# A change to a kernel

A Trainium2 kernel in raw Bass. Each change is traced through the code before it is run; then its result is given, and at the end why.

## The inputs

From the reference program:

~~~python
kernel_name = 'mk_decoder_preln_d1_seqx_r8_1c11e7'
~~~

The reference program's inputs, by name, type and shape:

~~~text
x: float32 [16, 256, 128]
ctx_1024: float32 [16, 1601, 128]
L0_attn_Wqkv: float32 [8, 24]
L0_attn_bqkv: float32 [24]
L0_attn_Wr: float32 [128, 128]
L0_attn_br: float32 [128]
L0_xattn_W: float32 [128, 128]
L0_xattn_b: float32 [128]
L0_ffn_gate_w: float32 [8, 128]
L0_ffn_gate_bias: float32 [8]
L0_ffn_w1: float32 [8, 256, 128]
L0_ffn_w2: float32 [8, 128, 256]
L0_ffn_w3: float32 [8, 256, 128]
L0_ffn_sw1: float32 [256, 128]
L0_ffn_sw2: float32 [128, 256]
L0_ffn_sw3: float32 [256, 128]
~~~

## The kernel

This version passes the check below. Parts that the changes do not touch are left out, as marked.

~~~python
from contextlib import ExitStack
import struct
import numpy as np
import concourse.bass as bass
from concourse import mybir
ALU = mybir.AluOpType
ACT = mybir.ActivationFunctionType
AX = mybir.AxisListType
F32 = mybir.dt.float32
F32R = mybir.dt.float32r
BF16 = mybir.dt.bfloat16
I32 = mybir.dt.int32
P = 128
B, S, D = 16, 256, 128
T = S // P
NT = B * T
H = 16
HE = D // H
# ... lines 19 to 30 left out
E = 8
# ... lines 32 to 40 left out
TOPK = 2
WIDE = 3
ROW = D + 2
REGION = B * S + 3 * P
PAIRS = (B * S * TOPK // P + E) // 2
SLOTS = 2 * PAIRS
SPARE = SLOTS - B * S * TOPK // P
SORTED = E * REGION + SPARE * P
DUMP = TOPK * B * S
# ... lines 50 to 54 left out
C_ID, C_MASK, C_U, C_ONE, C_CNT, C_BV, C_BR, C_BIAS, C_GB, C_REG, C_SLOT, C_AT, C_TIE, C_K, C_END = 0, 128, 256, 384, 512, 544, 672, 800, 804, 812, 820, 892, 964, 1028, 1044
TWO_ONES = struct.unpack("f", struct.pack("HH", 0x3F80, 0x3F80))[0]
def decoder_kernel(nc, x, ctx, ctxT, consts, wq, wk, wv, wr, wx, gate, w13, w2, out):
    with ExitStack() as stack:
        def sb(name, shape, dt=F32):
            return stack.enter_context(nc.sbuf_tensor(name, shape, dt))
# ... lines 61 to 63 left out
        dq = nc.dram_tensor("q_parts", [HA, 3, P // HA, S], BF16).ap()
        dk = nc.dram_tensor("k_stack", [HA, 6, P // HA, S], BF16).ap()
        dsort = nc.dram_tensor("sorted_rows", [SORTED, ROW], F32).ap()
        dy = nc.dram_tensor("routed_out", [DUMP, D], F32).ap()
        cst = sb("cst", [P, C_END])
# ... lines 69 to 74 stand in the diff
        w13_raw = sb("w13_raw", [P, WS])
        w13_hi = sb("w13_hi", [P, NE, 2 * INTER], F32R)
        w13_lo = sb("w13_lo", [P, NE, 2 * INTER], F32R)
        w2_sb = sb("w2_sb", [P, NE, INTER // P, D])
        ident = cst[:, C_ID:C_ID + P]
        upper = cst[:, C_U:C_U + P]
        ones = cst[:, C_ONE:C_ONE + P]
        xall = sb("xall", [P, NT, D])
# ... lines 83 to 85 left out
        xn1, xn2 = sb("xn1", [P, T, D]), sb("xn2", [P, T, D])
        xb = sb("xb", [P, T, D])
# ... lines 88 to 97 left out
        mx = sb("mx", [P, T, H, 2])
# ... lines 99 to 104 left out
        sv = sb("sv", [P, T, D])
        emsv = [sb(f"emsv{n}", [P, T, D]) for n in range(2)]
# ... lines 107 to 110 left out
        num = sb("num", [P, T, D])
        on = sb("on", [P, T, D])
# ... lines 113 to 118 left out
        info = sb("info", [P, NB, D])
# ... lines 120 to 136 left out
        def after(eng, name, count):
            if count > 0:
                eng.wait_ge(s[name], count)
# ... lines 140 to 147 left out
        xn3 = sb("xn3", [P, T, D])
        tri_bf, ones_bf = sb("tri_bf", [P, P], BF16), sb("ones_bf", [P, P], BF16)
        logit, ex, biased = (sb(n, [P, T, E]) for n in ("logit", "ex", "biased"))
        above = sb("above", [P, T, E, E])
        order = sb("order", [P, T, E])
        lmax, esum, erec = (sb(n, [P, T]) for n in ("lmax", "esum", "erec"))
        wsum = sb("wsum", [P, T, TOPK])
        oh = sb("oh", [P, T, TOPK, E])
        oh_bf = sb("oh_bf", [P, T, E], BF16)
# ... lines 157 to 164 stand in the diff
        tiles_f, tiles_end = sb("tiles_f", [1, E]), sb("tiles_end", [1, E])
        past = parts[0:1].rearrange("p c z t -> p (c z t)").bitcast(F32)[:, 0:SLOTS * E].rearrange("p (n e) -> p n e", e=E)
        past_n = kst[0][0:1].rearrange("p g t -> p (g t)").bitcast(F32)[:, 0:SLOTS * E].rearrange("p (n e) -> p n e", e=E)
        slot_e, slot_b, slot_at = (sb(n, [1, SLOTS]) for n in ("slot_e", "slot_b", "slot_at"))
        expert_i, from_i = sb("expert_i", [1, SLOTS], I32), sb("from_i", [1, SLOTS], I32)
# ... lines 170 to 173 left out
        sorted_in = [infoT[:, n * GT * ROW:(n + 1) * GT * ROW].rearrange("p (t r) -> p t r", r=ROW) for n in range(3)]
        sorted_in += [info[:].rearrange("p m d -> p (m d)")[:, n * GT * ROW:(n + 1) * GT * ROW].rearrange("p (t r) -> p t r", r=ROW)
# ... lines 176 to 178 left out
        gated = [xprob[n][:, 0:GN].rearrange("p (t i) -> p t i", t=2) for n in range(2)]
        hid = [xprobT[n][:].rearrange("p m n -> p (m n)")[:, 0:GN].rearrange("p (t i) -> p t i", t=2) for n in range(2)]
        hidT = [oT[:].rearrange("p n t -> p (n t)")[:, n * GN:(n + 1) * GN] for n in range(2)]
        routed = [vaug[0][:].rearrange("p t h e -> p (t h e)")[:, n * D:(n + 1) * D] for n in range(8)]
        back = [t[:, 0:E, :].rearrange("p e n -> p (e n)").bitcast(F32).rearrange("p (t d) -> p t d", d=D) for t in (w13_hi, w13_lo)]
        UP_BANKS, X_BANK, H_BANK = (0, 2), 5, 6
        EARLY_BANKS = (5, 6)
        for n in ("ln3_stats", "ln3_aggr", "ln3_eps", "ln3_rstd", "xn3_done", "xn3T_ps", "xn3T_sb", "x3_hi_done", "x3_lo_done",
                  "lg_ps", "lg_sb", "route", "shifted", "ex_done", "weigh", "picked", "rank_ps", "rank_read", "row_x", "placed", "sent",
                  "tri_done", "mx_zero", "pad_done", "home_done", "spare_out", "filled_set", "final", "slots_done", "blank_out", "pad_at_done", "info0_in", "info1_in", "x3_copied",
                  "up_ps", "silu_done", "h_done", "y_ps", "shared_done",
                  "in0", "in1", "in2", "in3", "in4", "in5", "sx_ps", "sx_hi", "sx_lo", "sup_ps", "sgate_done", "shid_done", "sT_ps", "sT_sb",
                  "sy_ps", "sy_sb", "sum_done"):
            s[n] = sem(n)
        for n in range(NGR):
            s[f"home{n}"] = sem(f"home{n}_out")
            s[f"back{n}"] = sem(f"back{n}_in")
        def moe_pe(pe):
# ... lines 197 to 208 left out
            def shared_down(g):
                pe.wait_ge(s["h_done"], 2 * g + 2)
                if g == EARLY:
                    pe.wait_ge(s["sy_sb"], SLOTS)
                after(pe, "shared_done", g - 1)
                for t in range(GT):
                    for z in range(2):
                        mm = pe.matmul(ps[:, Y_BANKS[g % 2], t * D:(t + 1) * D], lhsT=h[g % 2][z][:, t * P:(t + 1) * P],
# ... lines 217 to 231 left out
            def early_down(g):
# ... lines 233 to 238 left out
                for t in range(GT):
                    for z in range(2):
                        mm = pe.matmul(ps[:, Y_BANKS[1], t * D:(t + 1) * D], lhsT=h[g % 2][z][:, t * P:(t + 1) * P],
# ... lines 242 to 251 left out
            def sorted_x(g):
# ... lines 253 to 255 left out
                for t in range(GT):
                    mm = pe.transpose(ps[:, X_BANK, t * P:(t + 1) * P], sorted_in[g % SB][:, t, 0:D], ident)
                mm.then_inc(s["sx_ps"], 1)
            def experts_of(q):
                for j in (2 * q, 2 * q + 1):
                    expert[j] = pe.value_load(expert_i[0:1, j:j + 1], min_val=0, max_val=E)
            def sorted_up(q):
# ... lines 263 to 267 left out
                for t in range(2):
                    of = bass.ds(expert[2 * q + t], 1)
# ... lines 270 to 282 left out
            def sorted_down(q):
# ... lines 284 to 286 left out
                for t in range(2):
                    of = bass.ds(expert[2 * q + t], 1)
                    for z in range(2):
                        mm = pe.matmul(ps[:, Y_BANKS[q % 2], t * D:(t + 1) * D], lhsT=hidT[q % 2][:, (2 * t + z) * P:(2 * t + z + 1) * P],
                                       rhs=w2_sb[:, of, z, :].rearrange("p o n -> p (o n)"), start=(z == 0), stop=(z == 1))
                mm.then_inc(s["sy_ps"], 1)
            def rest():
# ... lines 294 to 298 left out
                pe.wait_ge(s["rank_read"], 3 * B)
                pe.wait_ge(s["filled_set"], B + 1)
                pe.wait_ge(s["x3_done"], 4 * B)
                pe.wait_ge(s["slots_done"], 1)
# ... lines 303 to 319 left out
            return early_up, early_down, rest
        def moe_act(act):
# ... lines 322 to 329 left out
            def silu(g, z):
                act.wait_ge(s["up_ps"], 2 * g + z + 1)
                if g == 0:
                    act.wait_ge(s["pv_ps"], NG * B)
                else:
                    act.wait_ge(s["h_done"], 2 * g - 1 + z)
                act.activation(sil[z], ps[:, EARLY_BANKS[0] if g < EARLY else 2 * z, :], ACT.Silu).then_inc(s["silu_done"], 1)
            def shared(g0, g1):
                for g in range(g0, g1):
                    silu(g, 0)
                    silu(g, 1)
# ... lines 341 to 358 left out
            def sorted_y(q):
                act.wait_ge(s["sy_ps"], q + 1)
                for t in range(2):
                    j = 2 * q + t
                    if j >= 8:
                        act.wait_ge(s[f"home{j % 8}"], 16 * (j // 8))
                    act.activation(routed[j % 8], ps[:, Y_BANKS[q % 2], t * D:(t + 1) * D], ACT.Copy,
                                   scale=sorted_in[(q // 2) % SB][:, 2 * (q % 2) + t, D:D + 1]).then_inc(s["sy_sb"], 1)
            def rest():
# ... lines 368 to 380 left out
            return shared_hi, silu, rest
        def moe_dve(dve):
            def hidden(g, z):
# ... lines 384 to 387 left out
            def add_shared(g):
# ... lines 389 to 391 left out
            def add_back(g):
                xg = xall[:, GT * g:GT * g + GT, :]
                dve.wait_ge(s[f"back{g}"], 16 * TOPK)
                dve.wait_ge(s["shared_done"], g + 1)
                for k in range(TOPK):
                    if k:
                        dve.wait_ge(s["sum_done"], 2 * g + 1)
                    dve.tensor_tensor(xg, back[k][:, GT * g:GT * g + GT, :], xg, ALU.add).then_inc(s["sum_done"], 1)
# ... lines 400 to 407 stand in the diff
                final(1, dve.scalar_tensor_tensor(tiles_i[:], filled[0:1, :], float(P - 1), base, ALU.add, ALU.subtract))
                final(2, dve.tensor_scalar(tiles_i[:], tiles_i[:], 7, None, ALU.logical_shift_right))
                final(3, dve.tensor_copy(tiles_f[:], tiles_i[:]))
# ... lines 411 to 416 stand in the diff
                final(9, dve.scalar_tensor_tensor(slot_at[:], slot_e[:], float(REGION), at, ALU.mult, ALU.add))
                dve.scalar_tensor_tensor(from_i[:], slot_b[:], float(-P), slot_at[:], ALU.mult, ALU.add).then_inc(s["slots_done"], 1)
            def sorted_lo(g):
                dve.wait_ge(s["sx_hi"], g + 1)
                if g >= 2:
                    dve.wait_ge(s["sup_ps"], 2 * g - 2)
                dve.tensor_tensor(xT_lo[g % 2], ps[:, X_BANK, :], xT_hi[g % 2].bitcast(F32), ALU.subtract).then_inc(s["sx_lo"], 1)
# ... lines 424 to 429 left out
            def rest():
# ... lines 431 to 435 left out
                for g in range(EARLY, NGR):
                    for z in range(2):
                        hidden(g, z)
                    if g > EARLY:
                        add_shared(g - 1)
                    if g >= EARLY + 2:
                        add_back(2 * (g - EARLY - 2))
                        add_back(2 * (g - EARLY - 2) + 1)
# ... lines 444 to 450 stand in the diff
                pool.wait_ge(s["sy_sb"], j + 1)
                pool.indirect_dma_start(dy, bass.IndirectOffsetOnAxis(ap=sorted_in[g % SB][:, j % GT, D + 1:D + 2].bitcast(I32), axis=0),
                                        routed[j % 8], None, bounds_check=DUMP - 1, oob_is_err=False
                                        ).then_inc(s[f"home{j % 8}"], 16)
            def shared_lo(g):
# ... lines 456 to 458 left out
                pool.tensor_tensor(x3_lo[g % 2], x3T[:, g * GN:(g + 1) * GN], x3_hi[g % 2].bitcast(F32), ALU.subtract).then_inc(s["x3_lo_done"], 1)
            def rest():
                for j in range(SLOTS):
# ... lines 462 to 464 left out
            return shared_lo, rest
# ... lines 466 to 479 left out
        def _(sp):
            xt = x.rearrange("b (t p) d -> p (b t) d", p=P)
            sp.dma_start(xall[:, 0:2 * T, :], xt[:, 0:2 * T, :]).then_inc(s["x_first_in"], 16)
            sp.dma_start(cst[:], consts).then_inc(s["consts_in"], 16)
            for dst, src in ((wq_sb, wq), (wk_sb, wk), (wv_sb, wv), (wr_sb, wr), (wx_sb, wx), (gate_sb, gate)):
                sp.dma_start(dst[:], src).then_inc(s["weights_in"], 16)
            def later_inputs(i):
# ... lines 487 to 492 left out
                elif i == 3:
                    sp.wait_ge(s["pad_done"], 2)
                    sp.dma_start(dsort[E * REGION:SORTED, :].rearrange("(n p) r -> p n r", p=P),
                                 pad[:].unsqueeze(1).to_broadcast([P, SPARE, ROW])).then_inc(s["spare_out"], 16)
# ... lines 497 to 507 left out
            def load_info(b, hf):
                if live(b):
                    after(sp, "xpv_ps", 4 * b - 1 + hf)
                    if hf == 0:
                        sp.dma_start(info[:, 0:7, :], ctx_rows(b)[:, 0:7, :]).then_inc(s["info0_in"], 16)
                    else:
# ... lines 514 to 526 stand in the diff
                    after(sp, f"stack{a}_in", 64 * b)
                    sp.dma_start(dq[a].rearrange("c p t -> p c t"), parts[64 * a:64 * a + 64, :, 0, :]).then_inc(s[f"parts{a}_out"], 16)
                    for c, (s0, s1) in enumerate(((0, 3), (3, 5), (5, 6))):
                        sp.dma_start(dk[a, s0:s1].rearrange("c p t -> p c t"),
                                     parts[64 * a:64 * a + 64, c, 1, :].unsqueeze(1).to_broadcast([64, s1 - s0, S])
# ... lines 532 to 552 left out
            def step(i):
# ... lines 554 to 563 left out
                blank_tails(k)
# ... lines 565 to 592 left out
                load_stack(3, 1)
                later_inputs(2)
            def finish():
                load_info(B - 2, 0)
                load_infoT(B - 1)
# ... lines 598 to 604 stand in the diff
            finish()
            def rows_at(g):
                return [sp.value_load(from_i[0:1, n:n + 1], min_val=0, max_val=SORTED - P) for n in range(GT * g, GT * g + GT)]
            sp.wait_ge(s["slots_done"], 2)
            first = rows_at(0)
            sp.wait_ge(s["spare_out"], 16)
            sp.wait_ge(s["blank_out"], 16 * E)
            sp.wait_ge(s["sent"], 64 * B)
            sp.wait_ge(s["x3_done"], 4 * B)
            sp.wait_ge(s["xpv_ps"], 4 * B)
            sp.wait_ge(s["info_hi_done"], 3 * B)
            sp.wait_ge(s["info_lo_done"], 2 * B)
            for g in range(SLOTS // GT):
                at = rows_at(g) if g else first
                if g >= SB:
                    for n in range(GT * (g - SB), GT * (g - SB + 1)):
                        sp.wait_ge(s[f"home{n % 8}"], 16 * (n // 8 + 1))
                for t in range(GT):
                    sp.dma_start(sorted_in[g % SB][:, t, :], dsort[bass.ds(at[t], P), :]).then_inc(s[f"in{g % SB}"], 16)
            for n in range(8):
                sp.wait_ge(s[f"home{n}"], 16 * (SLOTS // 8))
            home_tiles = dy.rearrange("(k p t) d -> p k t d", k=TOPK, p=P)
            for g in range(NGR):
                for n in range(TOPK):
# ... lines 629 to 635 left out
        def _(pe):
# ... lines 637 to 643 left out
            early_up, early_down, moe_rest = moe_pe(pe)
# ... lines 645 to 681 left out
            def maxima_T(b):
# ... lines 683 to 685 left out
                if live(b - 4):
                    pe.wait_ge(s["rank_read"], 3 * (b - 4) + 1)
                    pe.wait_ge(s["filled_set"], b - 4 + 2)
# ... lines 689 to 711 left out
            def out_T(b, t):
                if not live(b):
                    return
                if t == 0:
                    pe.wait_ge(s["oT_sb"], 2 * b + 2)
                    pe.wait_ge(s["mT_sb"], min(b + 2, B))
                    if live(b - 3):
                        pe.wait_ge(s["rank_read"], 3 * (b - 3) + 1)
                        pe.wait_ge(s["filled_set"], b - 3 + 2)
# ... lines 721 to 738 left out
            def value_sums(b):
# ... lines 740 to 743 left out
                pe.matmul(ps[:, MISC, S:S + P], lhsT=upper, rhs=v0, start=True, stop=False)
                pe.matmul(ps[:, MISC, S:S + P], lhsT=ones, rhs=v1, start=False, stop=True)
                pe.matmul(ps[:, MISC, S + P:2 * S], lhsT=upper, rhs=v1, start=True, stop=True).then_inc(s["sv_ps"], 1)
            def norms_T(i):
# ... lines 748 to 755 left out
                elif live(l):
                    pe.wait_ge(s["q2_sb"], 2 * B)
                    pe.wait_ge(s["rank_read"], 3 * (l - 1) + 1)
                    pe.wait_ge(s["filled_set"], l - 1 + 2)
# ... lines 760 to 764 left out
                if live(l):
                    pe.wait_ge(s["xn3_done"], 2 * l + 2)
                    for t in range(T):
                        mm = pe.transpose(ps[:, MISC, S + t * P:S + (t + 1) * P], xn3[:, t, :], ident)
# ... lines 769 to 799 left out
            def gate_logits(i):
# ... lines 801 to 811 left out
                mm.then_inc(s["lg_ps"], 1)
            def xn2_T(i):
# ... lines 814 to 817 left out
                if live(l):
                    pe.wait_ge(s["lg_sb"], l + 1)
# ... lines 820 to 829 left out
            def ranks(i):
                j, l = i - 2, i - 4
                if not live(l):
                    return
                if live(j):
                    pe.wait_ge(s["q2_sb"], 2 * j + 2)
                else:
                    pe.wait_ge(s["lg_sb"], l + 1)
                pe.wait_ge(s["picked"], l + 1)
                if l == 0:
                    pe.wait_ge(s["tri_done"], 2)
                pe.matmul(ps[:, MISC, 0:2 * E], lhsT=tri_bf[:], rhs=oh_bf[:].rearrange("p t e -> p (t e)"),
                          start=True, stop=False, skip_group_check=True)
                pe.matmul(ps[:, MISC, E:3 * E].rearrange("p (c e) -> p c e", c=2), lhsT=ones_bf[:],
                          rhs=oh_bf[:, 0, :].unsqueeze(1).to_broadcast([P, 2, E]), start=False, stop=False, skip_group_check=True)
                pe.matmul(ps[:, MISC, 2 * E:3 * E], lhsT=ones_bf[:], rhs=oh_bf[:, 1, :],
                          start=False, stop=True, skip_group_check=True).then_inc(s["rank_ps"], 1)
            def cross_scores(k, u):
                if not live(k):
# ... lines 849 to 883 left out
            def cross_values(k, u):
# ... lines 885 to 887 left out
                if u == 0:
                    after(pe, "x3_done", 4 * k)
                    pe.wait_ge(s["info0_in"], 16 * k + 16)
                if u == 1:
                    pe.wait_ge(s["info1_in"], 32 * k + 32)
# ... lines 893 to 900 left out
            def step(i):
# ... lines 902 to 941 left out
                ranks(i)
# ... lines 943 to 1019 left out
            def finish():
# ... lines 1021 to 1056 left out
                ranks(B)
# ... lines 1058 to 1093 left out
                ranks(B + 1)
# ... lines 1095 to 1106 left out
                cross_values(B - 1, 3)
                ranks(B + 2)
                early_up(1, 1)
                early_down(0)
                early_up(2, 0)
# ... lines 1112 to 1119 stand in the diff
                early_down(3)
            begin()
            for i in STEPS:
                step(i)
            finish()
            moe_rest()
        @block.scalar
        def _(act):
            act.wait_ge(s["consts_in"], 16)
            act.copy(ident_bf[:], ident).then_inc(s["const_done"], 1)
            act.copy(mask_bf[:], cst[:, C_MASK:C_MASK + P].unsqueeze(1).to_broadcast([P, NG, P])).then_inc(s["const_done"], 1)
            shared_hi, silu, moe_rest = moe_act(act)
# ... lines 1132 to 1144 left out
            def normalised3(b):
                if live(b):
                    after(act, "xn3T_ps", b)
                    after(act, "row_x", 2 * b)
                    normalised(b, rstd3, xn3, "ln3_rstd", "xn3_done")
            def cross_exp(k, u):
# ... lines 1151 to 1156 left out
                act.activation(xprob[hf][:, 0:HW[hf]], flat(0, HW[hf]), ACT.Exp, bias=xmax[:, u:u + 1],
# ... lines 1158 to 1182 left out
            def query_key(b):
                if live(b):
                    act.wait_ge(s["qk_ps"], b + 1)
                    after(act, "split_sub", 2 * b)
                    for z in range(2):
                        act.activation(qk[:, z, :], ps[:, MISC, z * S:(z + 1) * S], ACT.Identity,
                                       bias=cst[:, C_BIAS + z:C_BIAS + z + 1]).then_inc(s["qk_sb"], 1)
# ... lines 1190 to 1199 left out
            def write_second_parts():
                act.wait_ge(s["split_sub"], 2)
                act.dma_start(dq[1].rearrange("c p t -> p c t"), parts[64:P, :, 0, :]).then_inc(s["parts1_out"], 16)
                for c, (s0, s1) in enumerate(((0, 3), (3, 5), (5, 6))):
                    act.dma_start(dk[1, s0:s1].rearrange("c p t -> p c t"),
                                  parts[64:P, c, 1, :].unsqueeze(1).to_broadcast([64, s1 - s0, S])).then_inc(s["parts1_out"], 16)
# ... lines 1206 to 1228 left out
            def cross_query(j):
                if live(j):
                    act.wait_ge(s["q2_ps"], j + 1)
                    for dst in (q2_hi, q2):
                        act.activation(dst[:], ps[:, MISC, 0:S], ACT.Identity, bias=cst[:, C_BIAS + 2:C_BIAS + 3]).then_inc(s["q2_sb"], 1)
            def gate_logits(l):
                if live(l):
                    act.wait_ge(s["lg_ps"], l + 1)
                    after(act, "ex_done", 2 * l)
                    act.copy(logit[:].rearrange("p t e -> p (t e)"), ps[:, MISC, 0:T * E]).then_inc(s["lg_sb"], 1)
            def gate_exp(l):
                if live(l):
                    act.wait_ge(s["shifted"], l + 1)
                    after(act, "weigh", 3 * l)
# ... lines 1243 to 1248 stand in the diff
                    after(act, "emsv_done", b)
                    act.activation(em[:], negm[:], ACT.Exp, scale=SCALE).then_inc(s["em_done"], 1)
            def maxima_T(b):
                if live(b):
                    act.wait_ge(s["mT_ps"], b + 1)
# ... lines 1254 to 1267 left out
            def scales(k):
                if live(k):
                    act.wait_ge(s["xdiff_done"], k + 1)
                    act.activation(xc[:], xdiff[:], ACT.Exp).then_inc(s["xc_done"], 1)
            def p_exp(b, v):
# ... lines 1273 to 1278 left out
                act.activation(prob[n % 2][:, kind * 512:(kind + 1) * 512], ps[:, gamma_bank_of(b, v), :], ACT.Exp, scale=SCALE).then_inc(s["p_exp"], 1)
# ... lines 1280 to 1402 left out
            def finish():
# ... lines 1404 to 1443 left out
                silu(0, 0)
# ... lines 1445 to 1450 left out
                silu(0, 1)
# ... lines 1452 to 1468 left out
                gate_exp(B - 2)
                scales(B - 1)
                cross_copy(B - 1, 3, 0)
                silu(1, 0)
# ... lines 1473 to 1483 stand in the diff
                silu(3, 1)
                shared_hi(5)
            begin()
            for i in STEPS:
                step(i)
            finish()
            moe_rest()
        @block.vector
        def _(dve):
            dve.wait_ge(s["consts_in"], 16)
            dve.tensor_tensor(tri_bf[:], ones, upper, ALU.subtract).then_inc(s["tri_done"], 1)
            dve.tensor_copy(ones_bf[:], ones).then_inc(s["tri_done"], 1)
# ... lines 1496 to 1502 stand in the diff
                    for t in range(T):
                        dve.bn_stats(stt[:, t, :], xall[:, 2 * b + t, :]).then_inc(s[stats], 1)
                    dve.wait_ge(s[stats], 2 * b + 2)
                    after(dve, eps, 2 * b)
# ... lines 1507 to 1522 left out
            def first_rest(c):
                dve.wait_ge(s["split_cast"], c + 1)
                if c == 0:
                    dve.tensor_tensor(qk_r[:], qk[:], parts[:, 0], ALU.subtract).then_inc(s["split_sub"], 1)
                else:
                    dve.tensor_tensor(parts[:, 2], qk_r[:], parts[:, 1], ALU.subtract).then_inc(s["split_sub"], 1)
            def alpha_max(b, u):
# ... lines 1530 to 1534 left out
                if kind == 0:
                    dve.tensor_reduce(mx[:, 0, 4 * n:4 * n + 4, 0], bank.rearrange("p (c n) -> p c n", c=4), AX.X, ALU.max
                                      ).then_inc(s["alpha_max"], 1)
                else:
                    h = 4 * n + 2 * (kind - 1)
                    dve.tensor_reduce(mx[:, 1, h:h + 2, 0], bank.rearrange("p (c n) -> p c n", c=2), AX.X, ALU.max).then_inc(s["alpha_max"], 1)
            def negative_maxima(b):
# ... lines 1542 to 1545 left out
                dve.tensor_reduce(negm[:], mx[:], AX.X, ALU.max, negate=True).then_inc(s["negm_done"], 1)
# ... lines 1547 to 1549 left out
                dve.tensor_reduce(mq[:, :, :, 0, :], m.unsqueeze(4), AX.X, ALU.max).then_inc(s["msplit_step"], 1)
                dve.wait_ge(s["msplit_step"], 4 * b + 1)
                dve.tensor_tensor(r, m, mq[:, :, :, 0, :], ALU.subtract).then_inc(s["msplit_step"], 1)
                dve.wait_ge(s["msplit_step"], 4 * b + 2)
                dve.tensor_reduce(mq[:, :, :, 1, :], r.unsqueeze(4), AX.X, ALU.max).then_inc(s["msplit_step"], 1)
                dve.wait_ge(s["msplit_step"], 4 * b + 3)
                dve.tensor_tensor(mq[:, :, :, 2, :], r, mq[:, :, :, 1, :], ALU.subtract).then_inc(s["msplit_step"], 1)
            def value_heads(b):
                if live(b):
# ... lines 1559 to 1561 left out
                    dve.tensor_tensor(vaug[b % 2][:, :, :, 0:HE], ps[:, MISC, 0:S].rearrange("p (t h e) -> p t h e", t=T, e=HE),
                                      cst[:, C_BV:C_BV + D].rearrange("p (h e) -> p h e", e=HE).unsqueeze(1).to_broadcast([P, T, H, HE]),
# ... lines 1564 to 1577 left out
            def cross_add(k):
# ... lines 1579 to 1582 left out
                for hf in range(2):
                    if hf:
                        dve.wait_ge(s["x3_done"], 4 * k + 2)
                    for t in range(T):
                        u = 2 * t + hf
                        dve.scalar_tensor_tensor(xall[:, 2 * k + t:2 * k + t + 1, :], ps[:, V_BANK, u * P:(u + 1) * P].unsqueeze(1),
# ... lines 1589 to 1616 left out
            def query_low(j):
                if live(j):
                    dve.wait_ge(s["q2_sb"], 2 * j + 2)
                    dve.tensor_tensor(q2_lo[:], q2[:], q2_hi[:].bitcast(F32), ALU.subtract).then_inc(s["q2_lo_done"], 1)
            def route(l, n, ins):
                ins.then_inc(s["route"], 1)
                dve.wait_ge(s["route"], 7 * l + n)
            def by_choice(v):
                return v[:].unsqueeze(2).to_broadcast([P, T, TOPK, E])
            def gate_shift(l):
                if live(l):
                    dve.wait_ge(s["lg_sb"], l + 1)
                    after(dve, "ex_done", 2 * l)
                    dve.tensor_reduce(lmax[:], logit[:], AX.X, ALU.max, negate=True).then_inc(s["shifted"], 1)
            def choices(l):
                if not live(l):
                    return
                dve.wait_ge(s["ex_done"], 2 * l + 2)
                route(l, 1, dve.reciprocal(erec[:], esum[:]))
                for t in range(T):
                    dve.scalar_tensor_tensor(biased[:, t, :], ex[:, t, :], erec[:, t:t + 1], cst[:, C_GB:C_GB + E], ALU.mult, ALU.add
                                             ).then_inc(s["route"], 1)
                dve.wait_ge(s["route"], 7 * l + 3)
                route(l, 4, dve.tensor_tensor(above[:], biased[:].unsqueeze(2).to_broadcast([P, T, E, E]),
                                              biased[:].unsqueeze(3).to_broadcast([P, T, E, E]), ALU.subtract))
                route(l, 5, dve.tensor_tensor(above[:], above[:], cst[:, C_TIE:C_TIE + E * E].rearrange("p (e f) -> p e f", f=E)
                                              .unsqueeze(1).to_broadcast([P, T, E, E]), ALU.is_gt))
                route(l, 6, dve.tensor_reduce(order[:], above[:], AX.X, ALU.add))
                after(dve, "rank_ps", l)
                dve.tensor_scalar(oh_bf[:], order[:], TOPK - 0.5, None, ALU.is_lt).then_inc(s["picked"], 1)
                route(l, 7, dve.tensor_tensor(oh[:], order[:].unsqueeze(2).to_broadcast([P, T, TOPK, E]),
                                              cst[:, C_K:C_K + TOPK * E].rearrange("p (k e) -> p k e", e=E).unsqueeze(1)
                                              .to_broadcast([P, T, TOPK, E]), ALU.is_equal))
# ... lines 1650 to 1658 stand in the diff
                    return
                dve.wait_ge(s["rank_ps"], l + 1)
                dve.wait_ge(s["filled_set"], l + 1)
                dve.tensor_tensor(rank[:], ps[:, MISC, 0:T * E].rearrange("p (t e) -> p t e", t=T),
# ... lines 1663 to 1676 stand in the diff
                gate_shift(l)
                heads_out(g, 0)
                alpha_max(i, 8)
                cross_max(k, 3)
                alpha_max(i, 9)
                cross_min(k)
                choices(l)
# ... lines 1684 to 1687 left out
                places(l)
# ... lines 1689 to 1786 left out
            def finish():
# ... lines 1788 to 1791 left out
                choices(B - 4)
# ... lines 1793 to 1795 left out
                places(B - 4)
# ... lines 1797 to 1809 left out
                hidden(0, 0)
                hidden(0, 1)
# ... lines 1812 to 1817 left out
                choices(B - 3)
                places(B - 3)
# ... lines 1820 to 1823 left out
                choices(B - 2)
                cross_rec(B - 1)
                hidden(1, 0)
                cross_add(B - 1)
                statistics3(B - 1)
                hidden(1, 1)
# ... lines 1830 to 1840 stand in the diff
                hidden(3, 1)
                add_shared(3)
            begin()
            for i in STEPS:
                step(i)
            finish()
            moe_rest()
        @block.gpsimd
        def _(pool):
            pool.memset(minus_half[:], -0.5).then_inc(s["minus_half_done"], 1)
# ... lines 1851 to 1855 left out
            pool.memset(pad[:], 0.0).then_inc(s["pad_done"], 1)
            pool.wait_ge(s["pad_done"], 1)
            pool.iota(pad[:, D + 1:D + 2].bitcast(I32), pattern=[[0, 1]], base=NOWHERE, channel_multiplier=0).then_inc(s["pad_done"], 1)
            pool.iota(home[:].rearrange("p k t -> p (k t)"), pattern=[[B * S, TOPK], [1, NT]], base=0, channel_multiplier=NT
                      ).then_inc(s["home_done"], 1)
            shared_lo, moe_rest = moe_pool(pool)
            def inverse_deviation(b, mvt, r, aggr, eps, rs, used):
                if live(b):
# ... lines 1864 to 1868 left out
                    pool.tensor_tensor(r[:, 1, :], r[:, 0, :], minus_half[:, 0:T], ALU.pow).then_inc(s[rs], 1)
# ... lines 1870 to 1878 left out
            def normal_heads(j):
                if live(j):
# ... lines 1881 to 1883 left out
                    pool.tensor_tensor(on[:].rearrange("p t (h e) -> p (t h) e", e=HE), num[:].rearrange("p t (h e) -> p (t h) e", e=HE),
                                       rden[:].rearrange("p t h -> p (t h)").unsqueeze(2).to_broadcast([P, T * H, HE]), ALU.mult
                                       ).then_inc(s["on_done"], 1)
            def split_rest(b, c):
                if live(b):
                    pool.wait_ge(s["split_cast"], 2 * b + c + 1)
                    if c == 0:
                        pool.tensor_tensor(qk_r[:], qk[:], parts[:, 0], ALU.subtract).then_inc(s["split_sub"], 1)
                    else:
                        pool.tensor_tensor(parts[:, 2], qk_r[:], parts[:, 1], ALU.subtract).then_inc(s["split_sub"], 1)
            def weights_lo(b):
                if live(b):
                    pool.wait_ge(s["w13_hi_done"], b + 1)
                    cols = slice(b * WS, (b + 1) * WS)
                    pool.tensor_tensor(w13_lo[:].rearrange("p e n -> p (e n)")[:, cols], w13_raw[:],
                                       w13_hi[:].rearrange("p e n -> p (e n)").bitcast(F32)[:, cols], ALU.subtract
                                       ).then_inc(s["w13_lo_done"], 1)
            def masked_sums(b):
                if live(b):
# ... lines 1903 to 1905 left out
                    pool.tensor_tensor(emc[b % 2][:].rearrange("p t h -> p (t h)"), em[:].rearrange("p t h -> p (t h)"),
                                       cst[:, C_CNT:C_CNT + T * H], ALU.mult).then_inc(s["emc_done"], 1)
                    pool.wait_ge(s["sv_sb"], b + 1)
                    pool.tensor_tensor(emsv[b % 2][:].rearrange("p t (h e) -> p (t h) e", e=HE), sv[:].rearrange("p t (h e) -> p (t h) e", e=HE),
                                       em[:].rearrange("p t h -> p (t h)").unsqueeze(2).to_broadcast([P, T * H, HE]), ALU.mult
                                       ).then_inc(s["emsv_done"], 1)
            def cross_diff(k):
                if live(k):
                    pool.wait_ge(s["xmin_done"], k + 1)
                    n2 = xmax[:].rearrange("p (t f) -> p t f", f=2)
                    pool.tensor_tensor(xdiff[:].rearrange("p (t f) -> p t f", f=2), xmin[:].unsqueeze(2).to_broadcast([P, T, 2]), n2,
                                       ALU.subtract).then_inc(s["xdiff_done"], 1)
# ... lines 1918 to 1924 left out
            def cross_weight(k):
                if live(k):
                    pool.wait_ge(s["xrec_done"], k + 1)
                    pool.tensor_tensor(xw[:].rearrange("p (t f) -> p t f", f=2), xc[:].rearrange("p (t f) -> p t f", f=2),
                                       xrec[:].unsqueeze(2).to_broadcast([P, T, 2]), ALU.mult).then_inc(s["xw_done"], 1)
            def info_low(j, part):
                if live(j):
                    cols = (slice(0, H0), slice(H0, MF3))[part]
                    pool.wait_ge(s["info_hi_done"], 3 * j + part + 1)
                    pool.tensor_tensor(info_lo[:, cols], infoT[:, cols], info_hi[:, cols].bitcast(F32), ALU.subtract
                                       ).then_inc(s["info_lo_done"], 1)
            def masked(b, v):
# ... lines 1937 to 1940 left out
                w = prob[n % 2][:, kind * 512:(kind + 1) * 512]
                w = w.rearrange("p (c q) -> p c q", c=2)[:, :, 0:P] if kind < 2 else w.rearrange("p (c q) -> p c q", c=4)
                pool.affine_select(out=w, in_=w, compare_op=ALU.is_gt, fill=0.0, base=0,
                                   pattern=[[0, 4 if kind == 2 else 2], [1, P]], channel_multiplier=-1).then_inc(s["p_masked"], 1)
            def row_inputs(l):
# ... lines 1946 to 1967 stand in the diff
                    after(pool, "x2_done", j)
                    if j == 0:
                        pool.wait_ge(s["x_first_in"], 16)
                    if j == 2 or j == 4:
                        pool.wait_ge(s["x_in"], 8 * j)
                    pool.tensor_tensor(xb[:], xall[:, 2 * j:2 * j + T, :],
                                       cst[:, C_BR:C_BR + D].unsqueeze(1).to_broadcast([P, T, D]), ALU.add).then_inc(s["xb_done"], 1)
# ... lines 1975 to 2108 left out
            moe_rest()
def constants(bv, br, bq, bk, bx, gate_bias):
# ... lines 2111 to 2118 left out
    c[:, C_BV:C_BV + D] = bv
    c[:, C_BR:C_BR + D] = br
# ... lines 2121 to 2123 left out
    c[:, C_K:C_K + TOPK * E] = np.repeat(np.arange(TOPK), E)
    c[:, C_REG:C_REG + E] = np.arange(E) * REGION
    c[:, C_SLOT:C_SLOT + SLOTS] = np.arange(SLOTS)
    c[:, C_AT:C_AT + SLOTS] = np.arange(SLOTS) * P
    return c
def kernel(**inputs):
# ... lines 2130 to 2148 left out
    arrays = {
        "x": a["x"], "ctx": a["ctx_1024"], "ctxT": a["ctx_1024"][:, columns].transpose(0, 2, 1), "consts": consts,
        "wq": wq, "wk": wk, "wv": wv, "wr": a["L0_attn_Wr"], "wx": a["L0_xattn_W"].T, "gate": a["L0_ffn_gate_w"].T,
        "w13": np.concatenate([w1, w3], axis=1).reshape(B, WS, P).transpose(0, 2, 1),
        "w2": w2.reshape(NE, D, INTER // P, P).transpose(3, 0, 2, 1),
# ... lines 2154 to 2157 left out
    out = nc.dram_tensor("out", (B, S, D), F32, kind="ExternalOutput").ap()
# ... lines 2159 to 2161 left out
~~~

## The check

Each version is built for the chip and then run in the instruction-level simulator with its race detector on. The run must end, and the outputs must be finite and agree with the reference within bounds. A version can fail by a data race, a semaphore race, a deadlock, NaN or inf, wrong values, a read of memory that it has not written, or a refusal by the build. The simulator fills memory that was never written with NaN and refuses most reads of bytes that still belong to an earlier tile.

## Change 1, to the kernel above

~~~diff
--- before.py
+++ after.py
@@ -69,6 +69,7 @@
         ident_bf = sb("ident_bf", [P, P], BF16)
         mask_bf = sb("mask_bf", [P, NG, P], BF16)
         minus_half = sb("minus_half", [P, 2 * T])
+        idle = sb("idle", [P, 1])
         wq_sb, wk_sb, wv_sb = sb("wq_sb", [P, P]), sb("wk_sb", [P, P]), sb("wv_sb", [P, P])
         wr_sb, wx_sb = sb("wr_sb", [P, P]), sb("wx_sb", [P, P])
         gate_sb = sb("gate_sb", [P, E])
@@ -157,8 +158,8 @@
         ohw, ohr = sb("ohw", [P, T, TOPK, E]), sb("ohr", [P, T, TOPK, E])
         rank = sb("rank", [P, T, E])
         filled = sb("filled", [P, E])
-        place_f, place = sb("place_f", [P, T, TOPK]), sb("place", [P, T, TOPK], I32)
-        row = sb("row", [P, TOPK, T, ROW])
+        place_f, place = sb("place_f", [P, T, TOPK]), [sb(f"place{n}", [P, T, TOPK], I32) for n in range(2)]
+        row = [sb(f"row{n}", [P, TOPK, T, ROW]) for n in range(2)]
         home = sb("home", [P, TOPK, NT], I32)
         pad = sb("pad", [P, ROW])
         tiles_i, pad_at = sb("tiles_i", [1, E], I32), sb("pad_at", [1, E], I32)
@@ -400,8 +401,8 @@
             def final(n, ins):
                 ins.then_inc(s["final"], 1)
                 dve.wait_ge(s["final"], n)
-            def slots():
-                base, at = cst[0:1, C_REG:C_REG + E], cst[0:1, C_AT:C_AT + SLOTS]
+            def slot_marks():
+                base = cst[0:1, C_REG:C_REG + E]
                 number = cst[0:1, C_SLOT:C_SLOT + SLOTS].unsqueeze(2).to_broadcast([1, SLOTS, E])
                 dve.wait_ge(s["filled_set"], B + 1)
                 dve.wait_ge(s["p_exp"], 12 * B)
@@ -411,6 +412,8 @@
                 final(4, dve.tensor_tensor_scan(tiles_end[:], cst[0:1, C_ONE:C_ONE + E], tiles_f[:], 0.0, ALU.mult, ALU.add))
                 final(5, dve.tensor_tensor(past, number, tiles_end[:].unsqueeze(1).to_broadcast([1, SLOTS, E]), ALU.is_ge))
                 final(6, dve.tensor_tensor(past_n, past, tiles_f[:].unsqueeze(1).to_broadcast([1, SLOTS, E]), ALU.mult))
+            def slots():
+                at = cst[0:1, C_AT:C_AT + SLOTS]
                 final(7, dve.tensor_reduce(slot_e[:], past, AX.X, ALU.add))
                 final(8, dve.tensor_reduce(slot_b[:], past_n, AX.X, ALU.add))
                 dve.tensor_copy(expert_i[:], slot_e[:]).then_inc(s["slots_done"], 1)
@@ -444,7 +447,7 @@
                 add_shared(NGR - 1)
                 for g in range(2 * (NGR - EARLY - 2), NGR):
                     add_back(g)
-            return hidden, add_shared, slots, rest
+            return hidden, add_shared, slot_marks, slots, rest
         def moe_pool(pool):
             def sorted_home(j):
                 g = j // GT
@@ -514,13 +517,12 @@
                         sp.dma_start(info[:, 7:MB, :], ctx_rows(b)[:, 7:MB, :]).then_inc(s["info1_in"], 16)
                         sp.dma_start(info[0:MR, MB, :], ctx[b, MF:M, :]).then_inc(s["info1_in"], 16)
             def blank_tails(l):
-                if l == B - 2:
+                if l == B - 1:
                     sp.wait_ge(s["pad_at_done"], 1)
                     sp.wait_ge(s["pad_done"], 2)
                     for e in range(E):
-                        at = sp.value_load(pad_at[0:1, e:e + 1], min_val=0, max_val=E * REGION - 3 * P)
-                        sp.dma_start(dsort[bass.ds(at, 3 * P), :].rearrange("(n p) r -> p n r", p=P),
-                                     pad[:].unsqueeze(1).to_broadcast([P, 3, ROW])).then_inc(s["blank_out"], 16)
+                        at = sp.value_load(pad_at[0:1, e:e + 1], min_val=0, max_val=E * REGION - P)
+                        sp.dma_start(dsort[bass.ds(at, P), :], pad[:]).then_inc(s["blank_out"], 16)
             def write_parts(b, a):
                 if live(b):
                     sp.wait_ge(s["split_sub"], 2 * b + 2)
@@ -598,7 +600,7 @@
                 load_info(B - 2, 1)
                 load_info(B - 1, 0)
                 load_info(B - 1, 1)
-                blank_tails(B - 2)
+                blank_tails(B - 1)
             begin()
             for i in STEPS:
                 step(i)
@@ -1112,8 +1114,8 @@
                 norms_T(B + 3)
                 gate_logits(B + 3)
                 early_down(1)
+                ranks(B + 3)
                 early_up(2, 1)
-                ranks(B + 3)
                 early_down(2)
                 early_up(3, 0)
                 early_up(3, 1)
@@ -1243,6 +1245,8 @@
                     for t in range(T):
                         act.activation(ex[:, t, :], logit[:, t, :], ACT.Exp, bias=lmax[:, t:t + 1], accum_out=esum[:, t:t + 1]
                                        ).then_inc(s["ex_done"], 1)
+            def exp_again():
+                act.activation(idle[:], minus_half[:, 0:1], ACT.Exp)
             def maxima_exp(b):
                 if live(b):
                     act.wait_ge(s["negm_done"], b + 1)
@@ -1473,11 +1477,12 @@
                 cross_copy(B - 1, 3, 1)
                 silu(1, 1)
                 shared_hi(3)
+                exp_again()
                 normalised3(B - 1)
                 norms_T(B + 3)
-                silu(2, 0)
                 gate_logits(B - 1)
                 gate_exp(B - 1)
+                silu(2, 0)
                 silu(2, 1)
                 shared_hi(4)
                 silu(3, 0)
@@ -1496,7 +1501,7 @@
             dve.memset(mx[:], 0.0).then_inc(s["mx_zero"], 1)
             dve.wait_ge(s["mx_zero"], 1)
             dve.tensor_copy(filled[:], cst[:, C_REG:C_REG + E]).then_inc(s["filled_set"], 1)
-            hidden, add_shared, slots, moe_rest = moe_dve(dve)
+            hidden, add_shared, slot_marks, slots, moe_rest = moe_dve(dve)
             def statistics(b, stt, mvt, stats, aggr, eps):
                 if live(b):
                     after(dve, aggr, 2 * b)
@@ -1650,9 +1655,9 @@
                 dve.tensor_tensor(ohw[:], oh[:], by_choice(ex), ALU.mult).then_inc(s["weigh"], 1)
                 dve.wait_ge(s["weigh"], 3 * l + 1)
                 dve.tensor_reduce(wsum[:], ohw[:], AX.X, ALU.add).then_inc(s["weigh"], 1)
-                after(dve, "sent", 64 * l)
+                after(dve, "sent", 64 * (l - 1))
                 dve.wait_ge(s["weigh"], 3 * l + 2)
-                dve.tensor_tensor(row[:, :, :, D].rearrange("p k t -> p t k"), wsum[:],
+                dve.tensor_tensor(row[l % 2][:, :, :, D].rearrange("p k t -> p t k"), wsum[:],
                                   erec[:].unsqueeze(2).to_broadcast([P, T, TOPK]), ALU.mult).then_inc(s["weigh"], 1)
             def places(l):
                 if not live(l):
@@ -1663,14 +1668,14 @@
                                   filled[:].unsqueeze(1).to_broadcast([P, T, E]), ALU.add).then_inc(s["rank_read"], 1)
                 dve.wait_ge(s["rank_read"], 3 * l + 1)
                 dve.tensor_tensor(filled[:], filled[:], ps[:, MISC, T * E:(T + 1) * E], ALU.add).then_inc(s["filled_set"], 1)
-                if l == B - 2:
-                    dve.wait_ge(s["filled_set"], B)
+                if l == B - 1:
+                    dve.wait_ge(s["filled_set"], B + 1)
                     dve.tensor_copy(pad_at[:], filled[0:1, :]).then_inc(s["pad_at_done"], 1)
                 dve.tensor_tensor(ohr[:], oh[:], by_choice(rank), ALU.mult).then_inc(s["rank_read"], 1)
                 dve.wait_ge(s["rank_read"], 3 * l + 2)
                 dve.tensor_reduce(place_f[:], ohr[:], AX.X, ALU.add).then_inc(s["rank_read"], 1)
                 dve.wait_ge(s["rank_read"], 3 * l + 3)
-                dve.tensor_copy(place[:], place_f[:]).then_inc(s["placed"], 1)
+                dve.tensor_copy(place[l % 2][:], place_f[:]).then_inc(s["placed"], 1)
             def step(i):
                 f, g, j, k, l = i + 1, i - 1, i - 2, i - 3, i - 4
                 alpha_max(i, 7)
@@ -1830,11 +1835,12 @@
                 places(B - 2)
                 add_shared(0)
                 gate_shift(B - 1)
+                choices(B - 1)
                 hidden(2, 0)
+                places(B - 1)
                 add_shared(1)
-                choices(B - 1)
+                slot_marks()
                 hidden(2, 1)
-                places(B - 1)
                 slots()
                 hidden(3, 0)
                 add_shared(2)
@@ -1946,22 +1952,20 @@
                 if not live(l):
                     return
                 pool.wait_ge(s["xn3_done"], 2 * l + 2)
-                after(pool, "sent", 64 * l)
+                after(pool, "sent", 64 * (l - 1))
                 if l == 0:
                     pool.wait_ge(s["home_done"], 1)
-                pool.tensor_copy(row[:, :, :, 0:D], xn3[:].unsqueeze(1).to_broadcast([P, TOPK, T, D])).then_inc(s["row_x"], 1)
-                pool.tensor_copy(row[:, :, :, D + 1].bitcast(I32), home[:, :, 2 * l:2 * l + T]).then_inc(s["row_x"], 1)
+                pool.tensor_copy(row[l % 2][:, :, :, 0:D], xn3[:].unsqueeze(1).to_broadcast([P, TOPK, T, D])).then_inc(s["row_x"], 1)
+                pool.tensor_copy(row[l % 2][:, :, :, D + 1].bitcast(I32), home[:, :, 2 * l:2 * l + T]).then_inc(s["row_x"], 1)
             def send_rows(l):
                 if not live(l):
                     return
                 pool.wait_ge(s["placed"], l + 1)
                 pool.wait_ge(s["row_x"], 2 * l + 2)
                 pool.wait_ge(s["weigh"], 3 * l + 3)
-                if l == B - 1:
-                    pool.wait_ge(s["blank_out"], 16 * E)
                 for t in range(T):
                     for c in range(TOPK):
-                        pool.indirect_dma_start(dsort, bass.IndirectOffsetOnAxis(ap=place[:, t, c:c + 1], axis=0), row[:, c, t, :], None,
+                        pool.indirect_dma_start(dsort, bass.IndirectOffsetOnAxis(ap=place[l % 2][:, t, c:c + 1], axis=0), row[l % 2][:, c, t, :], None,
                                                 bounds_check=SORTED - 1, oob_is_err=False).then_inc(s["sent"], 16)
             def residual(j):
                 if live(j):
~~~

### Trace

1. Hunks, in order.
 - `idle` [P,1] is added in SBUF.
 - `place` and `row` become two buffers each, indexed `l % 2`.
 - `slots()` is split into `slot_marks()` (final 1 to 6) and `slots()` (final 7 to 9), and the `moe_dve` return changes with it.
 - `blank_tails` fires at `B - 1` instead of `B - 2` and writes P rows per expert instead of 3P. Its call in `finish` follows.
 - On PE, `ranks(B + 3)` moves ahead of `early_up(2, 1)`.
 - On ACT, `exp_again()` is new, and `silu(2, 0)` moves after the last gate.
 - On DVE, `choices`/`places`/`slot_marks` move; the `sent` wait in the weights becomes `64 * (l - 1)`; `pad_at` is taken at `B - 1`.
 - On Pool, the `sent` wait becomes `64 * (l - 1)`; rows and places use `l % 2`; the `blank_out` wait in `send_rows` goes away.

2. `idle`: is its input written first? `exp_again` reads `minus_half[:, 0:1]`, which `pool.memset(minus_half[:], -0.5)` fills at the start of the Pool program. Pool's `pow` uses `minus_half` for every reciprocal deviation, and ACT's `normalised3` takes `"ln3_rstd"` for earlier batches before this point. ACT is therefore after the memset. Nothing reads `idle`. Exp of an SBUF column into an SBUF column is legal on ScalarE. The growth is one row copy of 2*2*130*4 = 2080 bytes, 16 bytes of place, and a small column; the whole total cannot be formed from the printed lines.

3. The split of `slots`. `base` and `number` are used in final 1 and 5, both in `slot_marks`; `at` is used in final 9, in `slots`. The `final` counts still run 1 to 9 in order, with a wait after each. `past` lies over `parts` and `past_n` over `kst[0]`. Is either still in use now that the writes come earlier? `dve.wait_ge(s["p_exp"], 12 * B)` stays in front of them, so the last self-attention scores, which needed the stacked keys and the parts stored to DRAM, are finished. `final(1)` reads `filled` after `filled_set` reaches B + 1, which `places(B - 1)` supplies just before. This closes.

4. Deadlock in the new tail order.
 - PE runs `norms_T(B+3)`, `gate_logits(B+3)`, `early_down(1)`, `ranks(B+3)`, `early_up(2,1)`.
 - ACT runs `gate_logits(B-1)`, `gate_exp(B-1)`, `silu(2,0)`.
 - DVE runs `gate_shift(B-1)`, `choices(B-1)`, `hidden(2,0)`, `places(B-1)`, `add_shared(1)`, `slot_marks`, `hidden(2,1)`.

 PE's logits feed ACT's copy, which feeds `gate_shift`; that feeds `gate_exp` and then `choices`, which raises `picked` to 16 for `ranks`. `hidden(2,0)` needs `silu(2,0)`, whose inputs come from `early_up(2,0)`, earlier on PE. `places(B-1)` needs `rank_ps` 16, which PE issues before any `early_up(2,1)`. `early_down(1)` uses the result of `hidden(1,1)`, and `add_shared(0)` precedes `gate_shift`. No cycle appears in the printed part.

5. `blank_tails(B - 1)`. `pad_at` is copied after `filled_set >= B + 1`: one initial increment plus 16. Each expert's blank starts at its final count, so 128 rows reach past the end of the last partly filled tile. A fill can be at most 4096 rows of a 4480-row region, so the blank ends by row 4224 and stays inside the region. Do the blanks collide with the batch 15 rows, now that the `blank_out` wait is gone? Every place of batch 15 is below the final `filled` of its expert, so the rows are disjoint. SP waits for `blank_out` 128 and `sent` 1024 before any read. The `step` call with k = i - 3 does not need to reach 15, because `finish` calls it. This closes.

6. Row buffers: who reuses `row[l % 2]`, and behind what? Writers are Pool, `after(pool, "sent", 64 * (l - 1))`, and DVE, `after(dve, "sent", 64 * (l - 1))`. The last reader of the same buffer is the four indirect DMAs of batch l - 2. Each batch adds 4 * 16 = 64.
 - l = 0 and 1: no wait, fresh buffers.
 - l = 2: wait for 64, meant as all of batch 0.
 - l = 8: wait for 448, meant as batches 0 to 6.
 - l = 15: wait for 896, meant as batches 0 to 13.

 By count alone the target is right.

7. Can other increments meet that wait? At l = 2, `send_rows(1)` has been issued too, so up to 128 may arrive. `send_rows(1)` waits only for `placed` 2, `row_x` 4 and `weigh` 6. Behind these, `row_inputs(1)` and `choices(1)` both call `after(..., "sent", 0)`, which emits no wait. Nothing printed therefore makes batch 0's DMAs complete before batch 1's are issued. Eight DMAs can be in flight on `sent`; the value 64 may be three DMAs of batch 0 plus 16 increments from batch 1.

8. Does a shared Pool queue order them? The Trainium skill's page on DMA says each of 16 engines posts its own +1, that nothing orders DMAs across those engines, and that two in-flight DMAs sharing one semaphore can meet a wait before the earlier one has landed. It asks for one semaphore per in-flight slot. That closes the escape by queue order in the negative.

9. The same holds in the middle. At l = 8, batch 7 was issued after `row_inputs(7)` saw 384, which was meant for batches 0 to 5. Batch 6 may still be open, and its missing increments can be made up by batch 7's. Before the change the wait for `64 * l` drained everything issued before the next send, so the count had one meaning. The consequence is a write of `row[0]` or `place[0]` while an indirect DMA of batch l - 2 still reads it. `place[l % 2]` has no wait of its own and leans on the same one through DVE order.

10. Is a hidden `sent` wait possible? The Pool step body is left out, so an extra wait there cannot be excluded; the printed functions hold none that drains batch l - 1 before batch l goes out. In the rest of the kernel, pieces that are in flight together have separate semaphores: `in{g % SB}`, `home{j % 8}`, `info0_in` beside `info1_in`.

11. Weighing. The tail reorder, the blanks and the aliases close. The remaining fault is the single `sent` semaphore, now carrying two batches in flight with a wait for only the older. In the steps the sends lie a whole step apart, so values would probably come out right; a detector that judges order rather than timing should object at the wait in `row_inputs(2)` or `choices(2)`, the first with two batches outstanding. The dependent overwrite of `row[0]` would be a data race, but the ambiguous wait comes before it. The forecast is a semaphore race, with a pass possible if the simulator takes DMAs of one queue as ordered.

Verdict before the run: it fails with a semaphore race (chance of passing: 32 in 100).

### Result

The version failed with a semaphore race.

~~~text
SemaphoreRace: DVE (I-12914) waits for semaphore $204 sent >= 64, which can be met by Pool (I-15058) (incremented it to 16), Pool (I-15061) (incremented it to 32), Pool (I-15064) (incremented it to 48), Pool (I-15067) (incremented it to 64) and also by Pool (I-15158) (incremented it to 80), Pool (I-15161) (incremented it to 96), Pool (I-15164) (incremented it to 112), Pool (I-15167) (incremented it to 128): on hardware the wait may pass after either.
~~~

## Trying a fix

Step 7 found it: DVE I-12914 is the wait of `choices(2)` for `sent` 64, I-15058 to I-15067 are batch 0's four sends, I-15158 to I-15167 batch 1's. `send_rows` must order each batch behind its predecessor's completion.

~~~diff
--- before.py
+++ after.py
@@ -1964,4 +1964,5 @@
                 pool.wait_ge(s["row_x"], 2 * l + 2)
                 pool.wait_ge(s["weigh"], 3 * l + 3)
+                after(pool, "sent", 64 * l)
                 for t in range(T):
                     for c in range(TOPK):
~~~

Batch l - 1 is now issued only after `sent` reaches 64 * (l - 1), so its increments come after all those that both waits for that count need. The two buffers still let batch l be filled while batch l - 1 is in flight. No semaphore or memory is added, and the new wait depends only on DMAs already issued, so no cycle arises. What remains is a fault hidden behind this one, in the moved tail or the unordered blanks, whose rows are disjoint from batch 15's. Chance of passing: 88 in 100.

The patched version passed the check.

The pass confirms that, once each batch is sent only after its predecessor has landed, the reuse waits are sound in the simulator (the patched version was not run on a chip). It cures the fault but adds more order than needed: two batches' sends no longer overlap, though filling still does. "`send_rows` must order" is too strong: a semaphore per buffer, used at both reuse waits and in SP's final wait, would also serve by the rule.

## Why change 1 failed

The rule is the skill page on DMA, as in step 8: with two DMAs in flight on one semaphore, a wait can pass early. Before the change, `64 * l` in `row_inputs` and `choices` drained every earlier batch, and `send_rows(l)` came behind it through `row_x` and `weigh`.

The fault could show on a chip: the page reports such early passes on trn2, and rows could be overwritten while being sent (not run).

The trace in hindsight. The forecast was right. Steps 7 and 8 decided it, and the message names the DVE wait of the two that step 11 offered.

Step 10 is false in "pieces that are in flight together have separate semaphores": the eight `blank_out` DMAs share one, as do the two `info1_in` DMAs of a batch. `blank_out` is awaited only at its full `16 * E` = 128.

Step 4 rests partly on left-out bodies (`early_up`, `early_down`, `hidden`), and step 11's "a whole step apart" on the left-out Pool order. The patched version keeps the new tail order, the single blank tile and the missing `blank_out` wait, so its pass bears out steps 4 and 5 in the simulator; it does not show how far apart in time the sends lie. The overwrite of `row[0]` named in step 11 has the same cause: with the sends of consecutive batches in order, `64 * (l - 1)` again means that batch l - 2 has landed.

To carry over. When a buffer filled for DMA is doubled and its reuse wait is relaxed by one batch, check whether the newer batch's DMAs increment the same semaphore: a total that was unambiguous when everything drained can then be met by the wrong batch, so give each in-flight slot its own semaphore, wait for the total of everything issued, or order the newer batch's increments after the wait or after the increments that it counts, for example by issuing each batch only after the one before it has landed.
